# A change to a kernel

A Trainium2 kernel in raw Bass. Each change is traced through the code before it is run; then its result is given, and at the end why.

## The inputs

From the reference program:

~~~python
kernel_name = 'mk_xattn_seq_d2_seqx_r2_c9be3d'
~~~

The reference program's inputs, by name, type and shape:

~~~text
x: float32 [8, 100, 512]
ctx_1024: float32 [8, 722, 512]
L0_xattn_wq: float32 [512, 512]
L0_xattn_bq: float32 [512]
L0_xattn_wk: float32 [512, 512]
L0_xattn_bk: float32 [512]
L0_xattn_wv: float32 [512, 512]
L0_xattn_bv: float32 [512]
L0_xattn_wo: float32 [512, 512]
L0_xattn_bo: float32 [512]
L0_xattn_ln1_g: float32 [512]
L0_xattn_ln1_b: float32 [512]
L0_xattn_ln2_g: float32 [512]
L0_xattn_ln2_b: float32 [512]
L0_xattn_w1: float32 [512, 2048]
L0_xattn_b1: float32 [2048]
L0_xattn_w2: float32 [2048, 512]
L0_xattn_b2: float32 [512]
L1_xattn_Wq: float32 [512, 1024]
L1_xattn_Wk: float32 [512, 1024]
L1_xattn_Wv: float32 [512, 1024]
L1_xattn_Wfc: float32 [1024, 512]
L1_xattn_gamma: float32 [512]
L1_xattn_beta: float32 [512]
~~~

## The kernel

This version passes the check below. Parts that the changes do not touch are left out, as marked.

~~~python
from contextlib import ExitStack
import concourse.bass as bass
from concourse import mybir
P = 128
B, SQ, SK, E = 8, 100, 722, 512
ROWS = B * SQ
ET = E // P
KT = -(-SK // P)
KROWS = [min(P, SK - P * t) for t in range(KT)]
TROWS = [-(-r // 16) * 16 for r in KROWS]
SKP = P * (KT - 1) + TROWS[-1]
HALF = SK // 2
RT = -(-ROWS // P)
RROWS = [min(P, ROWS - P * t) for t in range(RT)]
QHALF = ROWS // 2
H = 16
# ... lines 17 to 22 stand in the diff
ALU = mybir.AluOpType
ACT = mybir.ActivationFunctionType
AX = mybir.AxisListType
PARTS = ((0, 0), (0, 1), (1, 0))
class Scope:
    def __init__(self, nc, name):
        self.nc, self.name, self.stack, self.sems = nc, name, ExitStack(), []
# ... lines 30 to 36 left out
    def sb(self, name, shape, dt=F32):
        return self.stack.enter_context(self.nc.sbuf_tensor(f"{self.name}_{name}", shape, dt))
    def ps(self, name, shape, dt=F32):
        return self.stack.enter_context(self.nc.psum_tensor(f"{self.name}_{name}", shape, dt))
    def sem(self, name):
        self.sems.append(self.nc.alloc_semaphore(f"{self.name}_{name}"))
        return self.sems[-1]
# ... lines 44 to 60 left out
class WeightSplit:
    def __init__(self, sc, jobs):
        self.jobs = list(jobs)
        if self.jobs:
            self.w32 = sc.sb("w32", [P, 2, ET, E])
            self.loaded = [sc.sem(f"w_loaded{i}") for i in range(2)]
            self.hi_made, self.lo_made = sc.sem("w_hi_made"), sc.sem("w_lo_made")
# ... lines 68 to 72 left out
    def hi(self, act, n):
        if 0 <= n < len(self.jobs):
            act.wait_ge(self.loaded[n % 2], 16 * (n // 2 + 1))
            act.activation(self.jobs[n][1], self.w32[:, n % 2, :self.jobs[n][1].shape[1]], ACT.Identity, scale=WS).then_inc(self.hi_made, 1)
    def lo(self, dve, n):
        if 0 <= n < len(self.jobs):
            _src, hi, lo = self.jobs[n]
# ... lines 80 to 86 stand in the diff
        self.w32 = sc.sb("fold_w32", [P, 2, ET, E])
        self.wg = sc.sb("fold_wg", [P, 2, ET, E])
        self.b_wide = sc.sb("b_wide", [P, ET, P])
# ... lines 90 to 95 stand in the diff
        for n, src in enumerate(self.sources):
            sp.dma_start(self.w32[:, n], src).then_inc(self.loaded[n], 16)
# ... lines 98 to 103 stand in the diff
            n = part - 1
            dve.wait_ge(self.loaded[n], 16)
            for k in range(ET):
                dve.tensor_scalar(self.wg[:, n, k, :], self.w32[:, n, k, :], self.g_col[:, k:k + 1], None, ALU.mult).then_inc(self.scaled, 1)
        if part in (3, 4):
# ... lines 109 to 115 stand in the diff
            for k in range(ET):
                dve.tensor_tensor(self.w32[:, n, k, :], self.wg[:, n, k, :], self.pmean[:, n, :], ALU.subtract).then_inc(self.centred, 1)
        if part in (5, 6):
# ... lines 119 to 125 stand in the diff
        pe.wait_ge(self.b_widened, ET)
        pe.wait_ge(self.loaded[n], 16)
        if n == 0:
            for m in range(ET):
                for k in range(ET):
                    last = pe.matmul(self.pbias[:, 0, m:m + 1], self.w32[:, 0, k, m * P:(m + 1) * P], self.b_col[:, k:k + 1],
                                     start=(k == 0), stop=(k == ET - 1))
        else:
            for k in range(ET):
                last = pe.matmul(self.pbias[:, 1, :], self.b_wide[:, k, :], self.w32[:, 1, k, :], start=(k == 0), stop=(k == ET - 1))
        last.then_inc(self.bias_ready, 1)
        pe.wait_ge(self.scaled, ET * (n + 1))
        for k in range(ET):
            last = pe.matmul(self.pmean[:, n, :], self.ones_mean[:], self.wg[:, n, k, :], start=(k == 0), stop=(k == ET - 1))
        last.then_inc(self.mean_ready, 1)
# ... lines 141 to 147 stand in the diff
    kt = len(lhs_tiles)
    with Scope(nc, name) as sc:
        if res is None:
            res = sc.sb("res", [P, RT, E])
# ... lines 152 to 156 left out
        mv = sc.sb("mv", [P, RT, 2])
        rstd = sc.sb("rstd", [P, RT])
# ... lines 159 to 321 left out
def columns_stage(nc, name, xT, w, m_tiles, func, bias_col, scale, outT, store=None, split=()):
# ... lines 323 to 327 left out
        acc_ready, made, hi_made, lo_made, stored = (sc.sem(n) for n in ("acc_ready", "made", "hi_made", "lo_made", "stored"))
# ... lines 329 to 382 left out
class Slots:
    def __init__(self, layer):
        self.layer = layer
        self.groups = 4 if layer == 0 else 2
        self.n = KT * self.groups
        self.heads = HG * self.groups
        at = [0, 1, 3, 4, 6, 7, 9, 10, 12, 13, 15, 16, 18, 21] if layer == 0 else [0, 0, 1, 1, 2, 2, 3, 3, 4, 6, 7, 8, 10, 11]
# ... lines 390 to 401 stand in the diff
            g, t = divmod(j, KT)
            if outs and j == self.out_t:
                uses.append(("out", 0))
            if t == MAX_T and (scores if g < self.groups - 1 else proj):
# ... lines 406 to 412 stand in the diff
            for q in range(s):
                before += len(self.misc(*self.kind(q)))
            return before + self.misc(*self.kind(s)).index(use) + 1
# ... lines 416 to 419 left out
def attention(nc, layer, ctx_d, q_d, w_k, w_v, kb_col, vb_row, ident, ident16, eps, score_bias, outT,
              next_weights, queries=None, spare=None):
    sl = Slots(layer)
    NG, NH, U = sl.groups, sl.heads, sl.units
    DK = 32 if layer == 0 else 64
    HPT = P // DK
    MR = 96 if layer == 0 else 64
    VC = 2 * DK + 1
    OC = VC if layer == 0 else DK + 1
    NPROJ = 14
    NSTACK = 3 * HPT
# ... lines 431 to 433 left out
    with Scope(nc, f"attn{layer}") as sc:
        ctxT = sc.sb("ctxT", [P, 2, 2, ET, SKP], F16)
        knat = sc.sb("knat", [P, 4, 2, SK], F16)
# ... lines 437 to 455 left out
        if layer == 0:
            osum = sc.sb("osum", [P, HG, DK])
            c32 = sc.sb("c32", [P, KT, E])
            cparts = sc.sb("cparts", [P, 2, 2, E], F16)
            stats = sc.sb("stats", [P, 2, 6])
            mv = sc.sb("mv", [P, KT, 2])
# ... lines 462 to 472 stand in the diff
                "q_acc_ready", "q_made", "q_hi_made", "q_lo_made", "q_stored"))
        p_proj = sc.ps("p_proj", [P, 2, 512])
# ... lines 475 to 478 left out
        misc16 = misc32[:].bitcast(F16)
# ... lines 480 to 489 stand in the diff
        p_lo_made = [sc.sem(f"p_lo_made{i}") for i in range(2)]
        stacked = [sc.sem(f"stacked{i}") for i in range(2)]
        q_loaded = [sc.sem(f"q_loaded{i}") for i in range(2)]
        NC = KT if layer == 0 else 2
        c_loaded = [sc.sem(f"c_loaded{i}") for i in range(NC)]
# ... lines 495 to 502 stand in the diff
            first = (NSLOT - n) // 2 + 1
            return [divmod(j - first, ET)] if isinstance(s, int) and s == U and first <= j < first + n else []
        def load_next_weights(sp):
            sp.wait_ge(proj_ready, NPROJ * U)
            for i, (src, _hi, _lo) in enumerate(next_weights):
                sp.dma_start(next_w32[i], src).then_inc(next_loaded, 16)
        def lo_count(u, g, t):
            return (u * NG + g) * (KT // 2) + (t // 2 + 1)
        def prob_lo(eng, u, g, t):
            r = KROWS[t]
            eng.wait_ge(p_hi_made, (u * NG + g) * KT + (t + 1))
# ... lines 514 to 538 stand in the diff
                    sp.wait_ge(sc_ready, NSLOT * (u - 1))
                h0 = 0 if layer == 0 else NH * par
                for i in range(NQ):
# ... lines 542 to 551 stand in the diff
                    part = lambda a: knat[DK * j:DK * j + DK, tiles, a, :]
                    if layer == 0:
                        for row, a in enumerate((0, 1, 0)):
                            sp.dma_start(kstack[0][DK * row:DK * row + DK, par, heads, :], part(a)).then_inc(stacked[i], 16)
                    else:
                        sp.dma_start(kstack[0][:DK, par, heads, :], part(0)).then_inc(stacked[i], 16)
                        sp.dma_start(kstack[0][DK:, par, heads, :], part(1)).then_inc(stacked[i], 16)
                        sp.dma_start(kstack[1][:DK, par, heads, :], part(0)).then_inc(stacked[i], 16)
            def place_onehot():
                sp.wait_ge(onehot_seeded, HG)
                rows = kstack[-1][MR:MR + 2 * HG]
                for par in range(2):
                    for g in range(NG):
# ... lines 565 to 640 stand in the diff
                for k in range(ET):
                    for wa, ca in PARTS:
                        flags = dict(start=(j == 0), stop=(j == 3 * ET - 1))
# ... lines 644 to 654 stand in the diff
            def max_scores(u, par, g, hh):
                n_use = (u * NG + g) * HG + hh
# ... lines 657 to 692 left out
            def times_v(u, par, g, hh):
# ... lines 694 to 703 left out
                for t in range(KT):
# ... lines 705 to 711 left out
                    else:
                        pe.matmul(p_pv[:, o:o + OC], ph, v[:, :OC], start=first, stop=False)
                        pe.matmul(p_pv[:, o:o + DK], ph, v[:, OC:], start=False, stop=False)
                        last = pe.matmul(p_pv[:, o:o + OC], pl, v[:, :OC], start=False, stop=end)
                if hh == HG - 1:
                    last.then_inc(pv_ready, 1)
            def out_transposes(s):
                pe.wait_ge(o_lo_made, s - 1)
                misc_wait(s, ("out", 0))
                for a in range(2):
                    for k in range(ET):
# ... lines 723 to 729 stand in the diff
                    if g < NG - 1 and has_scores and t < HG:
                        max_scores(s - 1, 1 - par, g + 1, t)
                    if g == NG - 1 and proj and t < HG:
                        max_scores(s, par, 0, t)
                    if has_scores:
                        scores(s, s - 1, 1 - par, g, t)
                    if outs and j == sl.out_t:
                        out_transposes(s)
                    if g < NG - 1 and has_scores and t == MAX_T:
                        max_transposes(s, (s - 1) * NG + (g + 2), g)
                    if g == NG - 1 and proj and t == MAX_T:
                        max_transposes(s, s * NG + 1, g)
                    if 0 <= t - PV_T < HG:
                        if g == 0 and outs:
                            times_v(s - 2, par, NG - 1, t - PV_T)
                        if g > 0 and has_scores:
# ... lines 746 to 752 stand in the diff
                if u >= 2:
                    pe.wait_ge(q_made, u - 1)
                for k in range(ET):
                    for i, (wa, xa) in enumerate(PARTS):
                        last = pe.matmul(p_sc[:, n, :QHALF], w[:, wa, k, m * P:(m + 1) * P],
# ... lines 758 to 762 left out
                pe.wait_ge(q_made, 2 * ET)
# ... lines 764 to 778 stand in the diff
                act.wait_ge(sc_ready, n_use + 1)
                if not (isinstance(u, int) and n_use < 3):
                    act.wait_ge(p_lo_made[1 - t % 2], lo_count(u, g, t - 3))
                act.activation(p32[:r, t % 3, :], p_sc[:r, t % 2, :HG * SQ], ACT.Exp,
                               bias=bias_col[:r, 0:1] if score_bias else 0.0).then_inc(exp_made, 1)
            def prob_hi(u, g, t):
# ... lines 785 to 790 left out
                act.copy(probs[:r, g % 2, 0, t, :HG * SQ], p32[:r, t % 3, :]).then_inc(p_hi_made, 1)
            def evacuate(u, par, a):
                if a < 8:
                    m, n = divmod(a, 2)
# ... lines 795 to 814 stand in the diff
                    act.wait_ge(proj_ready, NPROJ * u + (a + 1))
                    if t == 0 and not (isinstance(u, int) and u < 2):
                        act.wait_ge(pv_ready, (u - 1) * NG)
                    act.activation(vbuf[:r, par, t, :, 0:DK], p_proj[:r, a % 2, :].rearrange("p (h d) -> p h d", d=DK),
                                   ACT.Identity, scale=1.0 / WS).then_inc(v_hi_made, 1)
            def out_hi(s):
                act.wait_ge(o_made, (s - 1) * NG)
# ... lines 822 to 828 stand in the diff
                    if has_scores:
                        exp(s - 1, g, t)
# ... lines 831 to 837 stand in the diff
                        act.wait_ge(next_loaded, 16 * len(next_weights))
                        act.activation(next_weights[i][1][:, k], next_w32[i][:, k], ACT.Identity, scale=WS).then_inc(next_hi_made, 1)
                    if proj:
                        for a in sl.evac[j]:
                            evacuate(s, par, a)
                if has_scores:
                    prob_hi(s - 1, NG - 1, KT - 1)
            act.wait_ge(padded, 1)
            if layer == 0:
                for u in range(2 * ET):
                    act.wait_ge(q_acc_ready, u + 1)
                    if u >= 3:
# ... lines 850 to 862 stand in the diff
            def ctx_stats(b, t):
                r = KROWS[t]
                dve.wait_ge(c_loaded[t], 16 * b + 16)
                dve.bn_stats(stats[:r, t % 2, :], c32[:r, t, :]).then_inc(stats_made, 1)
                dve.drain()
                dve.bn_aggr(mv[:r, t, :], stats[:r, t % 2, :]).then_inc(mv_made, 1)
            def ctx_var(b):
                dve.wait_ge(mv_made, (b + 1) * KT)
# ... lines 871 to 881 stand in the diff
                if hh == 0 and not (isinstance(u, int) and n_use == 0):
                    dve.wait_ge(nm_made, u * NG + g)
                dve.tensor_reduce(nmax[:SQ, hh:hh + 1], p_max[:SQ, :, :HALF], AX.XY, ALU.max, negate=True).then_inc(max_made, 1)
            def split_max(s, u, g, prev):
# ... lines 886 to 890 left out
                dve.wait_ge(nm_hi_made, G + 1)
                dve.scalar_tensor_tensor(nmax_parts[:SQ, MR + HG:MR + 2 * HG], nmax[:SQ, :], -score_bias,
                                         nmax_parts[:SQ, MR:MR + HG], ALU.add, ALU.subtract).then_inc(nm_made, 1)
            def place_max(s, use, par, g):
# ... lines 895 to 912 stand in the diff
                    dve.wait_ge(v_hi_made, KT * u + (t + 1))
                    dve.scalar_tensor_tensor(vbuf[:r, par, t, :, DK + 1:], p_proj[:r, a % 2, :].rearrange("p (h d) -> p h d", d=DK),
                                             1.0 / WS, vbuf[:r, par, t, :, 0:DK], ALU.mult, ALU.subtract).then_inc(proj_freed, 1)
# ... lines 916 to 923 left out
            def out_copy(s, par, b):
                dve.wait_ge(misc_ready, sl.misc_count(s, ("out", 0)))
# ... lines 926 to 932 stand in the diff
                    if g < NG - 1:
                        nxt = (s - 1, g + 1) if has_scores else None
                    else:
                        nxt = (s, 0) if proj else None
                    if nxt and t < HG:
                        take_max(*nxt, t)
                        if t == HG - 1:
                            if g > 0:
                                prev = sl.misc_count(s, ("max", g - 1)) if has_scores else None
                            else:
                                prev = sl.misc_count(s - 1, ("max", NG - 1))
                            split_max(s, *nxt, prev)
                    if layer == 0 and prep:
                        if j in sl.stat:
# ... lines 947 to 957 stand in the diff
                            place_max(s, ("max", g), 1 - par, g + 1)
                        if g == NG - 1 and proj:
                            place_max(s, ("max", g), par, 0)
                    if t == PV_T + HG - 1:
                        if g == 0 and outs:
                            copy_pv(s - 2, NG - 1)
                        if g > 0 and has_scores:
                            copy_pv(s - 1, g - 1)
                    for i, k in next_tiles(s, j):
                        dve.wait_ge(next_hi_made, ET * i + (k + 1))
# ... lines 968 to 978 stand in the diff
                cols = slice(n * QHALF, (n + 1) * QHALF)
                dve.wait_ge(q_made, u + 1)
                dve.tensor_copy(qT[:, 0, m, cols], p32[:, u % 3, :]).then_inc(q_hi_made, 1)
                dve.wait_ge(q_hi_made, u + 1)
                dve.tensor_tensor(qT[:, 1, m, cols], p32[:, u % 3, :], qT[:, 0, m, cols], ALU.subtract).then_inc(q_lo_made, 1)
            dve.tensor_tensor(onehot[MR:MR + 2 * HG, :], ident[MR:MR + 2 * HG, MR:MR + HG],
                              ident[MR:MR + 2 * HG, MR + HG:MR + 2 * HG], ALU.add).then_inc(onehot_made, 1)
            dve.memset(probs[:, :, :, :, HG * SQ:], 0.0)
            dve.memset(nmax_parts[:], 0.0)
            if layer == 0:
                dve.memset(mv[:], 1.0)
                dve.memset(half_power[:], -0.5)
            dve.memset(vbuf[:, :, :, :, DK:DK + 1], 1.0)
            dve.memset(bias_col[:], score_bias).then_inc(padded, 1)
            dve.wait_ge(onehot_made, 1)
            for hh in range(HG):
                dve.tensor_copy(kstack[-1][MR:MR + 2 * HG, 0, hh, :],
                                onehot[MR:MR + 2 * HG, hh:hh + 1].to_broadcast([2 * HG, SK])).then_inc(onehot_seeded, 1)
            dve.wait_ge(padded, 1)
            if layer == 0:
                for t in range(KT):
                    ctx_stats(0, t)
                ctx_var(0)
# ... lines 1002 to 1027 stand in the diff
                cols = slice(g * HG * DK, (g + 1) * HG * DK)
                out = o32[:SQ, cols].rearrange("p (h d) -> p h d", d=DK)
# ... lines 1030 to 1040 left out
                else:
                    pool.tensor_tensor(out, pv_sb[:SQ, g % 2, :, :DK], recip, ALU.mult).then_inc(o_made, 1)
# ... lines 1043 to 1058 stand in the diff
                        if g > 0 and has_scores:
# ... lines 1060 to 1069 stand in the diff
    rows = lambda a: a.rearrange("b s e -> (b s) e")
    by_tile = lambda w: w.rearrange("(k p) n -> p k n", p=P)
# ... lines 1072 to 1083 left out
    with Scope(nc, "kernel") as top:
        ident = top.sb("ident", [P, P])
        ident16 = top.sb("ident16", [P, P], F16)
        ones_mean = top.sb("ones_mean", [P, P])
# ... lines 1088 to 1090 left out
        with Scope(nc, "l0") as l0:
            w_k = l0.sb("w_k", [P, 2, ET, E], F16)
            w_v = l0.sb("w_v", [P, 2, ET, E], F16)
            bqs_col = l0.sb("bqs_col", [P, ET])
            kb_col = l0.sb("kb_col", [P, ET])
            vb_row = l0.sb("vb_row", [P, E])
# ... lines 1097 to 1109 stand in the diff
            w_k = kv1.sb("w_k", [P, 2, ET, 2 * E], F16)
            w_v = kv1.sb("w_v", [P, 2, ET, 2 * E], F16)
# ... lines 1112 to 1160 left out
~~~

## The check

Each version is built for the chip and then run in the instruction-level simulator with its race detector on. The run must end, and the outputs must be finite and agree with the reference within bounds. A version can fail by a data race, a semaphore race, a deadlock, NaN or inf, wrong values, a read of memory that it has not written, or a refusal by the build. The simulator fills memory that was never written with NaN and refuses most reads of bytes that still belong to an earlier tile.

## Change 1, to the kernel above

~~~diff
--- before.py
+++ after.py
@@ -17,6 +17,7 @@
 FF = 4 * E
 FT = FF // P
 WS = 256.0
+KS = 4.0
 HG = 4
 MAX_T, PV_T = 4, 2
 F32, F16 = mybir.dt.float32, mybir.dt.float16
@@ -80,7 +81,8 @@
             dve.wait_ge(self.hi_made, n + 1)
             dve.scalar_tensor_tensor(lo, self.w32[:, n % 2, :lo.shape[1]], WS, hi, ALU.mult, ALU.subtract).then_inc(self.lo_made, 1)
 class NormFold:
-    def __init__(self, sc, sources, g_col, b_col, bk_col, bv_row, bq_col, bqs_col, q_scale, ones_mean, weights, kb_col, vb_row):
+    def __init__(self, sc, sources, g_col, b_col, bk_col, bv_row, bq_col, bqs_col, q_scale, ones_mean, weights, kb_col, vb_row, scales):
+        self.scales = scales
         self.sources, self.weights, self.ones_mean, self.q_scale = sources, weights, ones_mean, q_scale
         self.g_col, self.b_col, self.bk_col, self.bv_row, self.bq_col, self.bqs_col = g_col, b_col, bk_col, bv_row, bq_col, bqs_col
         self.kb_col, self.vb_row = kb_col, vb_row
@@ -90,6 +92,7 @@
         self.pbias = sc.ps("pbias", [P, 2, 512])
         self.pmean = sc.ps("pmean", [P, 2, 512])
         self.loaded = [sc.sem(f"fold_loaded{i}") for i in range(2)]
+        self.bk_scaled = sc.sem("bk_scaled")
         self.b_widened, self.scaled, self.bias_ready, self.mean_ready, self.centred, self.hi_made = (
             sc.sem(n) for n in ("b_widened", "w_scaled", "bias_ready", "mean_ready", "w_centred", "fold_hi_made"))
     def load(self, sp):
@@ -98,6 +101,7 @@
     def vector(self, dve, part):
         if part == 0:
             dve.tensor_scalar(self.bqs_col[:], self.bq_col[:], self.q_scale, None, ALU.mult)
+            dve.tensor_scalar(self.bk_col[:], self.bk_col[:], self.scales[0], None, ALU.mult).then_inc(self.bk_scaled, 1)
             for k in range(ET):
                 dve.tensor_copy(self.b_wide[:, k, :], self.b_col[:, k:k + 1].to_broadcast([P, P])).then_inc(self.b_widened, 1)
         if part in (1, 2):
@@ -109,7 +113,8 @@
             n = part - 3
             dve.wait_ge(self.bias_ready, n + 1)
             if n == 0:
-                dve.tensor_tensor(self.kb_col[:], self.pbias[:, 0, 0:ET], self.bk_col[:], ALU.add)
+                dve.wait_ge(self.bk_scaled, 1)
+                dve.scalar_tensor_tensor(self.kb_col[:], self.pbias[:, 0, 0:ET], self.scales[0], self.bk_col[:], ALU.mult, ALU.add)
             else:
                 dve.tensor_tensor(self.vb_row[:], self.pbias[:, 1, :], self.bv_row[:], ALU.add)
             dve.wait_ge(self.mean_ready, n + 1)
@@ -119,7 +124,7 @@
             n = part - 5
             w = self.weights[n]
             dve.wait_ge(self.hi_made, n + 1)
-            dve.scalar_tensor_tensor(w[:, 1], self.w32[:, n], WS, w[:, 0], ALU.mult, ALU.subtract)
+            dve.scalar_tensor_tensor(w[:, 1], self.w32[:, n], self.scales[n], w[:, 0], ALU.mult, ALU.subtract)
     def tensor(self, pe, n):
         if n not in (0, 1):
             return
@@ -141,7 +146,7 @@
     def scalar(self, act, n):
         if n in (0, 1):
             act.wait_ge(self.centred, ET * (n + 1))
-            act.activation(self.weights[n][:, 0], self.w32[:, n], ACT.Identity, scale=WS).then_inc(self.hi_made, 1)
+            act.activation(self.weights[n][:, 0], self.w32[:, n], ACT.Identity, scale=self.scales[n]).then_inc(self.hi_made, 1)
 def rows_stage(nc, name, ident16, res_d, w=None, lhs=(), res=None, bias=None, norm=None, keep=None, store=None, xT=None,
                vectors=(), late_vectors=(), split=(), fold=None):
     lhs_tiles = [(part, k) for part in lhs for k in range(part.shape[2])]
@@ -390,12 +395,12 @@
         self.proj = [[a for a in range(14) if at[a] == j] for j in range(self.n)]
         self.evac = [(self.proj[j - 1][-1:] if j else []) + self.proj[j][:-1] for j in range(self.n)]
         self.evac[-1] = self.evac[-1] + self.proj[-1][-1:]
-        self.k_lo = {j + 1: a // 2 for j in range(self.n) for a in self.evac[j] if a < 8 and a % 2}
         self.stat = {t: t for t in range(KT)} if layer == 0 else {}
         self.var_t = KT
-        self.ctx = {8: 0, 10: 1, 12: 2, 14: 3, 16: 4, 18: 5} if layer == 0 else {0: 0, 1: 1, 4: 2, 5: 3, 7: 4, 8: 5}
+        self.ctx = {8: 0, 10: 1, 12: 2, 14: 3, 16: 4, 18: 5} if layer == 0 else {2: 0, 6: 1, 9: 2}
         self.out_t = 9
         self.units = B if layer == 0 else 2 * B
+        self.per = self.units // B
     def misc(self, prep, proj, scores, outs):
         uses = []
         for j in range(self.n):
@@ -406,7 +411,7 @@
                 uses.append(("max", g))
         return uses
     def kind(self, s):
-        return (s + 1 < self.units, s < self.units, 1 <= s <= self.units, s >= 2)
+        return (s // self.per + 1 < B if isinstance(s, int) else True, s < self.units, 1 <= s <= self.units, s >= 2)
     def misc_count(self, s, use):
         before = 0
         if isinstance(s, int):
@@ -462,11 +467,15 @@
             var = sc.sb("var", [P, KT])
             half_power = sc.sb("half_power", [P, KT])
             rstd = sc.sb("rstd", [P, KT])
-            k32 = sc.sb("k32", [P, 2, SK])
         else:
             flat = spare[:].rearrange("p a k n -> p (a k n)")
             c32 = flat[:, :4 * E].bitcast(F32).rearrange("p (i n) -> p i n", i=2)
             cparts = flat[:, 4 * E:].rearrange("p (i a n) -> p i a n", i=2, a=2)
+            first32 = outT[0][:].rearrange("p a k r -> p (a k r)")[:, :2 * KT * E].bitcast(F32).rearrange("p (i n) -> p i n", i=KT)
+            first_parts = outT[1][:].rearrange("p a k r -> p (a k r)")[:, :2 * KT * E].rearrange("p (i a n) -> p i a n", i=KT, a=2)
+            first_loaded = [sc.sem(f"first_loaded{t}") for t in range(KT)]
+            first_hi_made = sc.sem("first_hi_made")
+            first_lo_made = [sc.sem(f"first_lo_made{i}") for i in range(2)]
         if queries:
             qT = kstack[0][:, 1].rearrange("p h s -> p (h s)")[:, :2 * ET * ROWS].rearrange("p (a m r) -> p a m r", a=2, m=ET)
             q_acc_ready, q_made, q_hi_made, q_lo_made, q_stored = (sc.sem(n) for n in (
@@ -480,10 +489,10 @@
         padded, onehot_made, onehot_seeded, onehot_placed = (sc.sem(n) for n in (
             "padded", "onehot_made", "onehot_seeded", "onehot_placed"))
         bias_col = sc.sb("score_bias", [P, 1])
-        (proj_ready, proj_freed, k_hi_made, k_lo_made, v_hi_made, max_ready, max_made, nm_hi_made, nm_made,
+        (proj_ready, proj_freed, k_hi_made, v_hi_made, max_ready, max_made, nm_hi_made, nm_made,
          misc_ready, misc_freed, sc_ready, exp_made, p_hi_made, pv_ready, pv_copied, recip_made,
          o_summed, o_normed, o_made, o_hi_made, o_lo_made) = (sc.sem(n) for n in (
-             "proj_ready", "proj_freed", "k_hi_made", "k_lo_made", "v_hi_made", "max_ready", "max_made",
+             "proj_ready", "proj_freed", "k_hi_made", "v_hi_made", "max_ready", "max_made",
              "nm_hi_made", "nm_made", "misc_ready", "misc_freed", "sc_ready", "exp_made", "p_hi_made",
              "pv_ready", "pv_copied", "recip_made", "o_summed", "o_normed", "o_made",
              "o_hi_made", "o_lo_made"))
@@ -495,8 +504,7 @@
         c_moved = [sc.sem(f"c_moved{i}") for i in range(2)]
         c_hi_made, c_lo_made = sc.sem("c_hi_made"), sc.sem("c_lo_made")
         if layer == 0:
-            stats_made, mv_made, var_made, rstd_made, c_normed = (sc.sem(n) for n in (
-                "stats_made", "mv_made", "var_made", "rstd_made", "c_normed"))
+            stats_made, mv_made, var_made, rstd_made = (sc.sem(n) for n in ("stats_made", "mv_made", "var_made", "rstd_made"))
         blk = sc.block()
         def next_tiles(s, j):
             n = ET * len(next_weights)
@@ -514,25 +522,34 @@
             eng.tensor_tensor(probs[:r, g % 2, 1, t, :HG * SQ], p32[:r, t % 3, :], probs[:r, g % 2, 0, t, :HG * SQ],
                               ALU.subtract).then_inc(p_lo_made[t % 2], 1)
         def steps(eng, step):
+            per = sl.per
             for s in range(2):
-                step(s, s % 2, sl.kind(s))
-            with eng.Fori(1, (U - 2) // 2) as i:
-                for par in range(2):
-                    step(2 * i + par, par, sl.kind(2))
+                step(s, s % 2, s // per, s // per % 2, sl.kind(s))
+            with eng.Fori(0, (U - 4) // (2 * per)) as i:
+                for n in range(2, 2 + 2 * per):
+                    step(2 * per * i + n, n % 2, 2 * i + n // per, n // per % 2, sl.kind(2))
             for s in range(U - 2, U + 2):
-                step(s, s % 2, sl.kind(s))
+                step(s, s % 2, s // per, s // per % 2, sl.kind(s))
         @blk.sync
         def _(sp):
-            def load_ctx_tile(u, b, t):
-                if not (isinstance(u, int) and u * KT + t < NC):
-                    sp.wait_ge(c_lo_made, u * KT + (t + 1 - NC))
+            def load_ctx_tile(b, t):
+                n = b * KT + t - (KT if layer else 0)
+                if n >= NC:
+                    sp.wait_ge(c_lo_made, n + 1 - NC)
                 r = KROWS[t]
-                sp.dma_start(c32[:r, t % NC, :], ctx_d[bass.ds(b, 1), P * t:P * t + r, :].rearrange("o p e -> (o p) e")
-                             ).then_inc(c_loaded[t % NC], 16)
-            def transpose_ctx(u, par, t):
+                sp.dma_start(c32[:r, t % NC, :], ctx_d[b, P * t:P * t + r, :]).then_inc(c_loaded[t % NC], 16)
+            def load_first(t):
+                r = KROWS[t]
+                sp.dma_start(first32[:r, t, :], ctx_d[0, P * t:P * t + r, :]).then_inc(first_loaded[t], 16)
+            def transpose_first(t):
                 r = TROWS[t]
-                sp.wait_ge(c_lo_made, u * KT + (t + 1))
-                sp.dma_start_transpose(ctxT[:, par, :, :, P * t:P * t + r].rearrange("p a k s -> p (a k) s"),
+                sp.wait_ge(first_lo_made[t % 2], t // 2 + 1)
+                sp.dma_start_transpose(ctxT[:, 0, :, :, P * t:P * t + r].rearrange("p a k s -> p (a k) s"),
+                                       first_parts[:r, t].rearrange("p a n -> p (a n)")).then_inc(c_moved[t % 2], 16)
+            def transpose_ctx(b, t):
+                r = TROWS[t]
+                sp.wait_ge(c_lo_made, b * KT + (t + 1) - (KT if layer else 0))
+                sp.dma_start_transpose(ctxT[:, b % 2, :, :, P * t:P * t + r].rearrange("p a k s -> p (a k) s"),
                                        cparts[:r, t % 2].rearrange("p a n -> p (a n)")).then_inc(c_moved[t % 2], 16)
             def load_q(u, par, b):
                 if not (isinstance(u, int) and u < 2):
@@ -542,10 +559,7 @@
                     n = 96 if layer == 0 else (128, 64)[i]
                     sp.dma_start(qstack[i][:n, par], q_d[128 * i:128 * i + n, h0:h0 + NH, bass.ds(b * SQ, SQ)]).then_inc(q_loaded[par], 16)
             def stack_k(u, par, i):
-                if layer == 0:
-                    sp.wait_ge(k_lo_made, 4 * u + (2 * i + 2))
-                else:
-                    sp.wait_ge(proj_freed, NPROJ * u + (4 * i + 4))
+                sp.wait_ge(proj_freed, NPROJ * u + (4 * i + 4))
                 tiles = slice(2 * i, 2 * i + 2)
                 for j in range(HPT):
                     heads = slice(2 * HPT * i + j, 2 * HPT * (i + 1), HPT)
@@ -565,76 +579,67 @@
                         if par or g:
                             sp.dma_start(rows[:, par, HG * g:HG * g + HG, :], rows[:, 0, 0:HG, :]).then_inc(onehot_placed, 16)
             if layer == 0:
-                def step(s, par, kind):
-                    prep, proj, _scores, _outs = kind
-                    if proj:
-                        load_q(s, par, s)
-                        stack_k(s, par, 0)
+                def unit(u, prep):
+                    load_q(u, u % 2, u)
+                    stack_k(u, u % 2, 0)
                     if prep:
                         for t in range(3):
-                            transpose_ctx(s + 1, 1 - par, t)
-                    if proj:
-                        stack_k(s, par, 1)
+                            transpose_ctx(u + 1, t)
+                    stack_k(u, u % 2, 1)
                     if prep:
                         for t in range(3, KT):
-                            transpose_ctx(s + 1, 1 - par, t)
-                    if not isinstance(s, int) or s + 2 < U:
+                            transpose_ctx(u + 1, t)
+                    if u + 2 < U:
                         for t in range(KT):
-                            load_ctx_tile(s + 2, s + 2, t)
+                            load_ctx_tile(u + 2, t)
                 for t in range(KT):
-                    load_ctx_tile(0, 0, t)
+                    load_ctx_tile(0, t)
                 for t in range(KT):
-                    transpose_ctx(0, 0, t)
-                    load_ctx_tile(1, 1, t)
+                    transpose_ctx(0, t)
+                    load_ctx_tile(1, t)
                 count = 0
                 for m in range(ET):
                     sp.wait_ge(q_lo_made, 2 * m + 2)
                     count += store_queries(sp, q_d, qT, m, q_stored)
                 sp.wait_ge(q_stored, 16 * count)
-                place_onehot()
-                for s in range(U):
-                    step(s, s % 2, sl.kind(s))
-                load_next_weights(sp)
             else:
-                def ahead(u, par, b, t):
-                    transpose_ctx(u, par, t)
+                def ahead(b, t):
+                    transpose_ctx(b, t)
                     if t + NC < KT:
-                        load_ctx_tile(u, b, t + NC)
-                def unit(u, par, b, more=True, after=True):
-                    b1 = b + 1 if par else b
-                    load_q(u, par, b)
-                    for i in range(2):
-                        stack_k(u, par, i)
-                        if more:
-                            ahead(u + 1, 1 - par, b1, 2 * i)
-                            ahead(u + 1, 1 - par, b1, 2 * i + 1)
-                    for t in range(2):
-                        if more:
-                            transpose_ctx(u + 1, 1 - par, 4 + t)
-                        if after:
-                            load_ctx_tile(u + 2, b + 1, t)
+                        load_ctx_tile(b, t + NC)
+                    elif b + 1 < B:
+                        load_ctx_tile(b + 1, t + NC - KT)
+                def unit(u, prep):
+                    load_q(u, u % 2, u // 2)
+                    stack_k(u, u % 2, 0)
+                    if prep:
+                        ahead(u // 2 + 1, 3 * (u % 2))
+                    stack_k(u, u % 2, 1)
+                    if prep:
+                        ahead(u // 2 + 1, 3 * (u % 2) + 1)
+                        ahead(u // 2 + 1, 3 * (u % 2) + 2)
+                for t in range(KT):
+                    load_first(t)
                 for t in range(NC):
-                    load_ctx_tile(0, 0, t)
+                    load_ctx_tile(1, t)
                 for t in range(KT):
-                    ahead(0, 0, 0, t)
-                    if t >= KT - 2:
-                        load_ctx_tile(1, 0, t - (KT - 2))
-                place_onehot()
-                for u in range(U):
-                    unit(u, u % 2, u // 2, more=u + 1 < U, after=u + 2 < U)
-                load_next_weights(sp)
+                    transpose_first(t)
+            place_onehot()
+            for u in range(U):
+                unit(u, sl.kind(u)[0])
+            load_next_weights(sp)
         @blk.tensor
         def _(pe):
             def misc_wait(s, use, first=False):
                 if not first:
                     pe.wait_ge(misc_freed, sl.misc_count(s, use) - 1)
-            def project(u, par, a):
+            def project(u, par, cpar, a):
                 n_use = NPROJ * u + a
                 if not (isinstance(u, int) and n_use < 2):
                     pe.wait_ge(proj_freed, NPROJ * u + (a - 1))
-                if a == 0:
+                if a == 0 and (layer == 0 or par == 0):
                     for i in range(2):
-                        pe.wait_ge(c_moved[i], 16 * (KT // 2) * u + 16 * (KT // 2))
+                        pe.wait_ge(c_moved[i], (16 // sl.per) * (KT // 2) * u + 16 * (KT // 2))
                 c0 = 0 if layer == 0 else E * par
                 bank = p_proj[:, a % 2, :]
                 j = 0
@@ -644,11 +649,11 @@
                         if a < 8:
                             m, n = divmod(a, 2)
                             last = pe.matmul(bank[:, :HALF], w_k[:, wa, k, c0 + m * P:c0 + (m + 1) * P],
-                                             ctxT[:, par, ca, k, n * HALF:(n + 1) * HALF], **flags)
+                                             ctxT[:, cpar, ca, k, n * HALF:(n + 1) * HALF], **flags)
                         else:
                             t = a - 8
                             r = KROWS[t]
-                            last = pe.matmul(bank[:r, :], ctxT[:, par, ca, k, P * t:P * t + r],
+                            last = pe.matmul(bank[:r, :], ctxT[:, cpar, ca, k, P * t:P * t + r],
                                              w_v[:, wa, k, c0:c0 + E], **flags)
                         j += 1
                 last.then_inc(proj_ready, 1)
@@ -723,7 +728,7 @@
                         o = (a * ET + k) * P
                         last = pe.transpose(misc16[:, o:o + SQ], oparts[:SQ, a, k * P:(k + 1) * P], ident16[:SQ, :SQ])
                 last.then_inc(misc_ready, 1)
-            def step(s, par, kind):
+            def step(s, par, b, cpar, kind):
                 prep, proj, has_scores, outs = kind
                 for j in range(sl.n):
                     g, t = divmod(j, KT)
@@ -746,7 +751,7 @@
                             times_v(s - 1, 1 - par, g - 1, t - PV_T)
                     if proj:
                         for a in sl.proj[j]:
-                            project(s, par, a)
+                            project(s, par, cpar, a)
             def project_queries(u):
                 xT, w, _bias, _scale = queries
                 m, n = divmod(u, 2)
@@ -764,15 +769,16 @@
             steps(pe, step)
         @blk.scalar
         def _(act):
-            def ctx_hi(u, t):
+            def ctx_hi(b, t):
                 r = KROWS[t]
+                if not (isinstance(b, int) and b == 0 and t < 2):
+                    act.wait_ge(c_moved[t % 2], 16 * (KT // 2) * b + 16 * (t // 2))
                 if layer == 0:
-                    act.wait_ge(c_normed, u * KT + (t + 1))
+                    act.wait_ge(rstd_made, b + 1)
+                    act.activation(cparts[:r, t % 2, 0, :], c32[:r, t, :], ACT.Identity, scale=rstd[:r, t:t + 1]).then_inc(c_hi_made, 1)
                 else:
-                    act.wait_ge(c_loaded[t % NC], 16 * (KT // NC) * u + 16 * (t // NC + 1))
-                if not (isinstance(u, int) and u == 0 and t < 2):
-                    act.wait_ge(c_moved[t % 2], 16 * (KT // 2) * u + 16 * (t // 2))
-                act.copy(cparts[:r, t % 2, 0, :], c32[:r, t % NC, :]).then_inc(c_hi_made, 1)
+                    act.wait_ge(c_loaded[t % NC], 16 * (KT // NC) * (b - 1) + 16 * (t // NC + 1))
+                    act.copy(cparts[:r, t % 2, 0, :], c32[:r, t % NC, :]).then_inc(c_hi_made, 1)
             def exp(u, g, t):
                 n_use = (u * NG + g) * KT + t
                 r = KROWS[t]
@@ -795,20 +801,10 @@
                     cols = slice(n * HALF, (n + 1) * HALF)
                     src = p_proj[:, a % 2, :HALF]
                     act.wait_ge(proj_ready, NPROJ * u + (a + 1))
-                    if layer == 0:
-                        if n == 0 and not (isinstance(u, int) and 4 * u + m < 2):
-                            act.wait_ge(k_lo_made, 4 * u + (m - 1))
-                        act.activation(k32[:, m % 2, cols], src, ACT.Identity, bias=kb_col[:, m:m + 1],
-                                       scale=1.0 / WS).then_inc(proj_freed, 1)
-                        if n == 1:
-                            act.wait_ge(proj_freed, NPROJ * u + (a + 1))
-                            if m % 2 == 0 and not (isinstance(u, int) and u == 0):
-                                act.wait_ge(stacked[m // 2], 16 * NSTACK * u)
-                            act.copy(knat[:, m, 0, :], k32[:, m % 2, :]).then_inc(k_hi_made, 1)
-                    else:
-                        if n == 0 and m % 2 == 0 and not (isinstance(u, int) and u == 0):
-                            act.wait_ge(stacked[m // 2], 16 * NSTACK * u)
-                        act.activation(knat[:, m, 0, cols], src, ACT.Identity, scale=1.0 / WS).then_inc(k_hi_made, 1)
+                    if n == 0 and m % 2 == 0 and not (isinstance(u, int) and u == 0):
+                        act.wait_ge(stacked[m // 2], 16 * NSTACK * u)
+                    act.activation(knat[:, m, 0, cols], src, ACT.Identity, bias=kb_col[:, m:m + 1] if layer == 0 else 0.0,
+                                   scale=1.0 if layer == 0 else 1.0 / WS).then_inc(k_hi_made, 1)
                 else:
                     t = a - 8
                     r = KROWS[t]
@@ -822,7 +818,7 @@
                 if not (isinstance(s, int) and s == 2):
                     act.wait_ge(misc_ready, sl.misc_count(s - 1, ("out", 0)))
                 act.copy(oparts[:SQ, 0, :], o32[:SQ, :]).then_inc(o_hi_made, 1)
-            def step(s, par, kind):
+            def step(s, par, b, cpar, kind):
                 prep, proj, has_scores, outs = kind
                 for j in range(sl.n):
                     g, t = divmod(j, KT)
@@ -831,7 +827,7 @@
                         if j > 0:
                             prob_hi(s - 1, *divmod(j - 1, KT))
                     if prep and j in sl.ctx:
-                        ctx_hi(s + 1, sl.ctx[j])
+                        ctx_hi(b + 1, sl.ctx[j] + (3 * par if layer else 0))
                     if outs and j == sl.out_t - 2:
                         out_hi(s)
                     for i, k in next_tiles(s, j):
@@ -850,13 +846,14 @@
                         act.wait_ge(q_lo_made, u - 2)
                     act.activation(p32[:, u % 3, :], p_sc[:, u % 2, :QHALF], ACT.Identity, bias=queries[2][:, u // 2:u // 2 + 1],
                                    scale=queries[3]).then_inc(q_made, 1)
-                    if u >= 3:
-                        ctx_hi(0, u - 3)
-                ctx_hi(0, KT - 1)
+                    if u >= 2:
+                        ctx_hi(0, u - 2)
                 act.wait_ge(q_lo_made, 2 * ET)
             else:
                 for t in range(KT):
-                    ctx_hi(0, t)
+                    r = KROWS[t]
+                    act.wait_ge(first_loaded[t], 16)
+                    act.copy(first_parts[:r, t, 0, :], first32[:r, t, :]).then_inc(first_hi_made, 1)
             steps(act, step)
         @blk.vector
         def _(dve):
@@ -871,11 +868,11 @@
                 if not (isinstance(b, int) and b == 0):
                     dve.wait_ge(rstd_made, b)
                 dve.tensor_scalar(var[:], mv[:, :, 1], eps, None, ALU.add).then_inc(var_made, 1)
-            def ctx_norm(b, t):
+            def ctx_lo(b, t):
                 r = KROWS[t]
-                dve.wait_ge(rstd_made, b + 1)
-                dve.tensor_scalar(c32[:r, t, :], c32[:r, t, :], mv[:r, t, 0:1], rstd[:r, t:t + 1],
-                                  ALU.subtract, ALU.mult).then_inc(c_normed, 1)
+                dve.wait_ge(c_hi_made, b * KT + (t + 1))
+                dve.scalar_tensor_tensor(cparts[:r, t % 2, 1, :], c32[:r, t, :], rstd[:r, t:t + 1], cparts[:r, t % 2, 0, :],
+                                         ALU.mult, ALU.subtract).then_inc(c_lo_made, 1)
             def take_max(u, g, hh):
                 n_use = (u * NG + g) * HG + hh
                 dve.wait_ge(max_ready, n_use + 1)
@@ -895,18 +892,14 @@
                 dve.wait_ge(misc_ready, sl.misc_count(s, use))
                 src = misc16[MR:MR + 2 * HG, :SQ].rearrange("p (o q) -> p o q", o=1).to_broadcast([2 * HG, HG, SQ])
                 dve.tensor_copy(qstack[-1][MR:MR + 2 * HG, par, HG * g:HG * g + HG, :], src).then_inc(misc_freed, 1)
-            def k_lo(u, m):
-                dve.wait_ge(k_hi_made, 4 * u + (m + 1))
-                dve.tensor_tensor(knat[:, m, 1, :], k32[:, m % 2, :], knat[:, m, 0, :], ALU.subtract).then_inc(k_lo_made, 1)
             def evacuate(u, par, a):
                 if a < 8:
                     m, n = divmod(a, 2)
                     cols = slice(n * HALF, (n + 1) * HALF)
-                    if layer == 1:
-                        dve.wait_ge(k_hi_made, 8 * u + (a + 1))
-                        ins = dve.scalar_tensor_tensor(knat[:, m, 1, cols], p_proj[:, a % 2, :HALF], 1.0 / WS,
-                                                       knat[:, m, 0, cols], ALU.mult, ALU.subtract)
-                        ins.then_inc(proj_freed, 1)
+                    dve.wait_ge(k_hi_made, 8 * u + (a + 1))
+                    shift, op = (kb_col[:, m:m + 1], ALU.add) if layer == 0 else (1.0 / WS, ALU.mult)
+                    dve.scalar_tensor_tensor(knat[:, m, 1, cols], p_proj[:, a % 2, :HALF], shift, knat[:, m, 0, cols],
+                                             op, ALU.subtract).then_inc(proj_freed, 1)
                 else:
                     t = a - 8
                     r = KROWS[t]
@@ -926,7 +919,7 @@
                 src = misc16.rearrange("p (a k s) -> p a k s", a=2, k=ET)[:, :, :, :SQ]
                 out = outT[0 if layer == 0 else par]
                 dve.tensor_copy(out[:, :, :, bass.ds(b * SQ, SQ)], src).then_inc(misc_freed, 1)
-            def step(s, par, kind, batch=None):
+            def step(s, par, b, cpar, kind):
                 prep, proj, has_scores, outs = kind
                 for j in range(sl.n):
                     g, t = divmod(j, KT)
@@ -947,11 +940,11 @@
                             ctx_stats(s + 1, sl.stat[j])
                         if j == sl.var_t:
                             ctx_var(s + 1)
-                        if j + 1 in sl.ctx:
-                            ctx_norm(s + 1, sl.ctx[j + 1])
+                    if layer == 0 and prep and j - 1 in sl.ctx:
+                        ctx_lo(s + 1, sl.ctx[j - 1])
                     if outs and j == sl.out_t:
-                        out_copy(s, par, s - 2 if layer == 0 else batch)
-                    if has_scores and j > 0 and (t - 1) % 2:
+                        out_copy(s, par, b - 2 if layer == 0 else b - 1)
+                    if layer == 1 and has_scores and j > 0 and (t - 1) % 2:
                         prob_lo(dve, s - 1, *divmod(j - 1, KT))
                     if t == MAX_T:
                         if g < NG - 1 and has_scores:
@@ -968,11 +961,9 @@
                         dve.scalar_tensor_tensor(next_weights[i][2][:, k], next_w32[i][:, k], WS, next_weights[i][1][:, k],
                                                  ALU.mult, ALU.subtract)
                     if proj:
-                        if layer == 0 and j in sl.k_lo:
-                            k_lo(s, sl.k_lo[j])
                         for a in sl.evac[j]:
                             evacuate(s, par, a)
-                if has_scores:
+                if layer == 1 and has_scores:
                     prob_lo(dve, s - 1, NG - 1, KT - 1)
             def split_queries(u):
                 m, n = divmod(u, 2)
@@ -1002,26 +993,24 @@
                 for u in range(2 * ET):
                     split_queries(u)
                     if u >= 2:
-                        ctx_norm(0, u - 2)
-                steps(dve, step)
+                        ctx_lo(0, u - 2)
             else:
-                for s in range(2):
-                    step(s, s, sl.kind(s))
-                with dve.Fori(1, (U - 2) // 2) as i:
-                    for par in range(2):
-                        step(2 * i + par, par, sl.kind(2), i - 1)
-                for s in range(U - 2, U + 2):
-                    step(s, s % 2, sl.kind(s), s // 2 - 1)
+                for t in range(1, KT, 2):
+                    r = KROWS[t]
+                    dve.wait_ge(first_hi_made, t + 1)
+                    dve.tensor_tensor(first_parts[:r, t, 1, :], first32[:r, t, :], first_parts[:r, t, 0, :],
+                                      ALU.subtract).then_inc(first_lo_made[1], 1)
+            steps(dve, step)
         @blk.gpsimd
         def _(pool):
-            def ctx_lo(u, t):
+            def ctx_lo(b, t):
                 r = KROWS[t]
-                pool.wait_ge(c_hi_made, u * KT + (t + 1))
+                pool.wait_ge(c_hi_made, (b - 1) * KT + (t + 1))
                 pool.tensor_tensor(cparts[:r, t % 2, 1, :], c32[:r, t % NC, :], cparts[:r, t % 2, 0, :], ALU.subtract).then_inc(c_lo_made, 1)
             def ctx_rstd(b):
                 pool.wait_ge(var_made, b + 1)
                 if not (isinstance(b, int) and b == 0):
-                    pool.wait_ge(c_normed, b * KT)
+                    pool.wait_ge(c_lo_made, b * KT)
                 pool.tensor_tensor(rstd[:], var[:], half_power[:], ALU.pow).then_inc(rstd_made, 1)
             def normalise(u, g):
                 G = u * NG + g
@@ -1043,16 +1032,16 @@
             def out_lo(s):
                 pool.wait_ge(o_hi_made, s - 1)
                 pool.tensor_tensor(oparts[:SQ, 1, :], o32[:SQ, :], oparts[:SQ, 0, :], ALU.subtract).then_inc(o_lo_made, 1)
-            def step(s, par, kind):
+            def step(s, par, b, cpar, kind):
                 prep, proj, has_scores, outs = kind
                 for j in range(sl.n):
                     g, t = divmod(j, KT)
-                    if has_scores and j > 0 and (t - 1) % 2 == 0:
+                    if has_scores and j > 0 and (layer == 0 or (t - 1) % 2 == 0):
                         prob_lo(pool, s - 1, *divmod(j - 1, KT))
                     if layer == 0 and prep and j == sl.var_t:
                         ctx_rstd(s + 1)
-                    if prep and j in sl.ctx:
-                        ctx_lo(s + 1, sl.ctx[j])
+                    if layer == 1 and prep and j in sl.ctx:
+                        ctx_lo(b + 1, sl.ctx[j] + 3 * par)
                     if t == PV_T + HG - 1:
                         if g == 0 and outs:
                             normalise(s - 2, NG - 1)
@@ -1060,10 +1049,16 @@
                             normalise(s - 1, g - 1)
                     if outs and j == sl.out_t - 1:
                         out_lo(s)
+                if layer == 0 and has_scores:
+                    prob_lo(pool, s - 1, NG - 1, KT - 1)
             if layer == 0:
                 ctx_rstd(0)
-            for t in range(KT):
-                ctx_lo(0, t)
+            else:
+                for t in range(0, KT, 2):
+                    r = KROWS[t]
+                    pool.wait_ge(first_hi_made, t + 1)
+                    pool.tensor_tensor(first_parts[:r, t, 1, :], first32[:r, t, :], first_parts[:r, t, 0, :],
+                                       ALU.subtract).then_inc(first_lo_made[0], 1)
             steps(pool, step)
 def bass_two_cross_attentions(nc, x, ctx, wq, bq, wk, bk, wv, bv, wo, bo, ln1_g, ln1_b, ln2_g, ln2_b, w1, b1, w2, b2,
                               wq1, wk1, wv1, wfc, gamma, beta, out):
@@ -1097,13 +1092,13 @@
             with Scope(nc, "q0") as q0:
                 g_row, b_row, bv_row = (q0.sb(n, [P, E]) for n in ("g_row", "b_row", "bv_row"))
                 g_col, b_col, bk_col, bq_col = (q0.sb(n, [P, ET]) for n in ("g_col", "b_col", "bk_col", "bq_col"))
-                scale0 = 32.0 ** -0.5
+                scale0 = 32.0 ** -0.5 / KS
                 rows_stage(nc, "rows_q0", ident16, x_rows, norm=(1e-5, g_row, b_row), xT=x_parts,
                            vectors=[(g_row, ln1_g), (b_row, ln1_b)], late_vectors=[(bv_row, bv), (g_col, ln1_g), (b_col, ln1_b),
                                     (bk_col, bk), (bq_col, bq)],
                            split=part_jobs(columns(wq), w_qo),
                            fold=((by_tile(wk), by_tile(wv)), g_col, b_col, bk_col, bv_row, bq_col, bqs_col, scale0,
-                                 ones_mean, (w_k, w_v), kb_col, vb_row))
+                                 ones_mean, (w_k, w_v), kb_col, vb_row, (KS, WS)))
             attention(nc, 0, ctx, q0_d, w_k, w_v, kb_col, vb_row, ident, ident16, 1e-5, 0.0, [x_parts],
                       next_weights=part_jobs(columns(wo), w_qo), queries=(x_parts, w_qo, bqs_col, scale0 / WS))
         with Scope(nc, "kv1") as kv1:
~~~

### Trace

1. Hunks in order.
   - `KS = 4.0` is added.
   - `NormFold` takes `scales`, gains semaphore `bk_scaled`, scales `bk_col` in place, and uses `scales[n]` for `kb_col` and the weight halves.
   - `Slots`: `k_lo` goes, layer 1 `ctx` becomes `{2: 0, 6: 1, 9: 2}`, and `per` and `kind` change.
   - `attention`: `k32`, `k_lo_made` and `c_normed` go. `first32` and `first_parts` alias `outT[0]` and `outT[1]`, with three new semaphore names.
   - `steps` is re-unrolled and passes `b, cpar`.
   - SP: context loads and transposes run once per batch. `stack_k` waits on `proj_freed` in both layers.
   - PE: `project` reads `ctxT[:, cpar]`.
   - ACT: `ctx_hi` scales by `rstd`; K high goes straight into `knat`.
   - DVE: `ctx_norm` and `k_lo` go; `ctx_lo` and K low are added for layer 0. Its layer 0 `prob_lo` goes.
   - Pool: all of `prob_lo` in layer 0, `ctx_lo` only in layer 1, and the even first tiles.
   - Caller: `scale0` is divided by KS, and `(KS, WS)` is passed.

2. Scaling. The weights carry 4, so PSUM holds 4·(c·rstd)W. `kb_col` is pbias·4 + bk·4, and `bk_scaled` is awaited before `bk_col` is read. `knat` therefore holds 4k. Queries use `queries[3]` = scale0/WS and `bqs_col` = bq·scale0, both with the 1/4 included, so the scores cancel. V keeps WS on both sides. An fp16 low part below 1e-4 may be subnormal, with steps near 6e-8, which is small beside values near 0.1. Correct.

3. Is the mean lost with `ctx_norm`? The new `ctx_hi` and `ctx_lo` multiply only by `rstd`. The weights are `wg - pmean`, and `pmean` is the `ones_mean` product over all `ET` input tiles, so every weight column has zero sum over e. The constant mean·rstd contributes nothing. The line `ALU.subtract).then_inc(self.centred, 1)` closes it.

4. `steps`. Layer 0: U=8, per=1, Fori 0..1, n=2,3 gives s=2..5, then 6..9. Layer 1: U=16, per=2, three trips, n=2..5 gives s=2..13, then 14..17. At n=4, b=2i+2 and cpar=0; at n=3, b=2i+1 and cpar=1. `out_copy` takes b-1 in layer 1: s=2,3 give 0 and s=17 gives 7. `prep` ends after s=13 in layer 1 and after s=6 in layer 0. Every index is covered.

5. Layer 0 K path. ACT reads bank `a % 2` after `proj_ready` and increments `k_hi_made`. DVE waits 8u+a+1, reads the same bank with `kb_col` as pointer scalar and one PSUM tensor, then increments `proj_freed`. PE reuses the bank at 14u+a-1, which is use n-2 freed. Only DVE now increments `proj_freed`, so its count is ordered. `stack_k` at 14u+4i+4 covers both halves of m=2i and 2i+1. For overwriting, ACT waits `stacked` at 16·12·u on n==0 with even m, and DVE follows ACT. Closed.

6. Layer 0 context. Slot t is loaded at n=6b+t and waits `c_lo_made` n-5 for n≥6, so all readers of the old tile have finished. ACT waits `rstd_made` b+1 and `c_moved` 48b+16(t//2); DVE waits `c_hi_made` 6b+t+1. The Pool's rstd rewrite waits `c_lo_made` 6b, after both rstd readers. The prelude has `ctx_hi(0, u-2)` against `ctx_lo(0, u-2)`, u=2..7, which gives six tiles on both sides.
   - Cycle? `ctx_hi` t=2 at j=12 needs the transpose of t=0, whose low half DVE makes at j=9. t=5 at j=18 needs the transpose of t=3, made at j=15; SP reaches it after `stack_k(u, 1)`, whose last bank a=7 is evacuated at j=10. No cycle appears.

7. Pool `prob_lo` in layer 0. At j it handles j-1, with tile 23 after the loop. `exp(j)` waits on tile j-3: t=0 of group G waits 3G-1 on `p_lo_made[1]`, which is the old tile 3. Increments per semaphore remain three per group. The Pool's j=6 wait on `var_made` comes from DVE j=6, and ACT needs the Pool's tile 5 only at j=8. Closed. The layer 1 odd/even split stays with DVE and Pool.

8. Layer 1 ring. Batch 1 tiles 0 and 1 load without a wait; n=2 waits `c_lo_made` 1. `ctx_hi(1, 0)` waits `c_loaded[0]` 16 and `c_moved[0]` 48; `ctx_hi(1, 2)` waits 32 and 64. In the odd unit tile 5 at j=9 needs load 5, issued after the transpose of tile 3, which follows `stack_k(u, 0)` (a=3 evacuated at j=2) and the Pool's j=2. The transpose of t=4 leads to load (b+1, 0), n=6b, waiting 6b-1, which is exactly tile (b, 4). `project` waits 24u+48 on even u: 48, 96, up to 384 at u=14, eight batches of 48.
   - Overwriting `ctxT[(b+1)%2]`: SP has passed `proj_freed` 28b+4, so all of unit 2b-1 is projected. Closed.

9. Semaphore race on `c_moved`? Three first transposes per parity can be in flight together, each adding 16. The Trainium skill's DMA page warns that in-flight DMAs sharing one semaphore make partial counts ambiguous. The first waits are the full 48, and the next transpose on it needs `c_lo_made`, behind `ctx_hi(1, ·)`, which itself waits 48. Later transposes of one parity are one at a time. All transposes issue from SP, one stream.

10. First-batch buffers. `first32` takes 6144 fp16 of 2·4·800=6400 if `outT` has the shape that its other views imply; as F32 that is 6·512. `first_parts` takes 6·2·512=6144. ACT waits `first_loaded[t]`; odd tiles wait `first_hi_made` t+1 on DVE and even ones on the Pool. `out_copy` first writes `outT` at s=2, after PE passed `c_moved` 48, so every reader of the aliases is done.

11. Padding rows. The last tile has KROWS 82 and TROWS 96, so `transpose_first(5)` reads `first_parts[:96, 5]` while only 82 rows are written. The old ring slot had rows 82..95 from tiles 1 and 3; here slot 5 has no earlier tile. Would stale or NaN data matter numerically? It lands in `ctxT` columns 722..735; `project` reads to 2·361=722 and `P * t + r` with r=82, so no result uses it. Whether the bytes were written before depends on `outT[1]`, whose allocation and earlier use are among the left-out lines (1112 to 1160). No printed line shows a refused read; this stays an open risk, not a finding.

12. Neighbouring items. Removed semaphores have no surviving waits: `c_normed` becomes `rstd_made` on ACT and `c_lo_made` on the Pool, and `k_lo_made` becomes `proj_freed` in `stack_k`. `bk_col` is read beside `bq_col` in part 0, and its load wait is left out. Removing `k32` only frees space.

13. Forecast: the counts, banks and scales close on the printed lines. The riskiest access is the 96-row transpose of `first_parts` slot 5. Its extra columns are kept out of every result by `HALF` and `KROWS` in `project`; its source bytes rest on unseen lines. A pass is more likely, with an unwritten read as the main alternative.

Verdict before the run: it passes the check (chance of passing: 64 in 100).

### Result

The version read memory that it had not written, or went out of bounds.

~~~text
RuntimeError: Attempt to read data for sbuf tensor attn_out1_o1_upper (id: 89) accessed memory that's potentially conflicting with
  - mlp_w1 (line 39, 
~~~

## Trying a fix

Step 11 left this open. `attn_out1_o1_upper` is likely `outT[1]`, where `first_parts` lies; rows 82 to 95 of slot 5 still belong to `mlp_w1`. "Line 39" goes with `mlp_w1`; the rest is cut. A zeroing memset ordered before both writers is needed.

~~~diff
--- before.py
+++ after.py
@@ -980,4 +980,6 @@
                 dve.memset(mv[:], 1.0)
                 dve.memset(half_power[:], -0.5)
+            else:
+                dve.memset(first_parts[KROWS[-1] // 32 * 32:TROWS[-1], KT - 1], 0.0)
             dve.memset(vbuf[:, :, :, :, DK:DK + 1], 1.0)
             dve.memset(bias_col[:], score_bias).then_inc(padded, 1)
~~~

The memset covers partitions 64 to 95 in both halves. It precedes the increment of `padded`, which ACT and DVE await before writing rows up to 81; SP's transpose follows through `first_lo_made`. No count, semaphore or allocation is added. Layer 0 evidently ran, so the main remaining risk is a second fault in layer 1's new loop or ring, which the early stop may have hidden. Chance of passing: 80 in 100.

The patched version passed the check.

The run confirms that the padding rows were the refused read and that the check finds no second fault; the patched version was not run on a chip. The memset cures the fault, since those rows now have a writer before the transpose. No result changes, and no part of the change is given up. Rows 64 to 81 are written twice, because the memset starts at 64.

## Why change 1 failed

The check's rule for most reads, this transpose's among them, is that a read needs every byte written under the tensor's own name, whether or not a result uses it. It comes from the check's statement on earlier tiles. Before the change each tile went through slot `t % 2` of `cparts`, so tiles 1 and 3 had filled the padding rows before tile 5 was transposed. Stale bytes there on a chip would reach no result.

The trace in hindsight. Step 11 stopped short in its closing: it had the failing read and then left it as "an open risk, not a finding" because the buffer's earlier use was unseen. That assumed unseen writes to `outT[1]` might cover the rows. Apart from the writes to `first_parts` itself, which end at row 81 in slot 5, the first printed writer of `outT[1]` is `out_copy`, after the transposes. By the check's own statement unwritten bytes and, in most reads, another tensor's bytes are refused, so most likely only a write on a left-out line could have saved the read; the run shows that there was none. Showing that no result uses the columns answers wrong values, not this rule.

The step's remark on the old ring holds, and the ring still protects `transpose_ctx`.

Step 13 named the right access and alternative but ranked a pass above it. Step 6 also has a wrong index: in layer 0 bank a=7 is projected at j=10, but `self.evac` puts a slot's last bank in the next slot, so it is evacuated at j=11; that is still before j=15, so the step's conclusion stands.

To carry over. When the source of a read moves to other memory, as here from a reused ring of staging slots to one slot per tile, compare the rows that are read with the rows written to that very place; under this check, rounding 82 rows up to 96 needs a writer for the padding even if no result uses it.
